# Modulated attention, gated recurrence, top-two experts and a tanh RNN

A Trainium2 kernel in raw Bass, and a series of changes to it. Each change is traced through the code, then its result is given.

The kernel runs attention, a gated recurrence, routed experts, and a shared expert beside an RNN, each as engine programs ordered by semaphores. Attention is pipelined over `ROUNDS = range(-3, B + 1)`: in round `r` the engines work on batches from `r + 4` (normalisation on DVE) back to `r - 1` (projection). Pool rotates queries and keys and forms their low halves, ACT and DVE empty the PSUM banks that the tensor engine fills, and sync moves each batch's max row into `QT`. Alongside these rounds sync loads 40 weight pieces into `raw_piece`, Pool splits each into a high and a low part, and sync stores both to `halves`. The expert stage reads those halves back, with the expert number taken at run time from `which`.

## The inputs

The reference program's inputs, by name, type and shape:

~~~text
x: float32 [16, 256, 256]
cond_1024: float32 [16, 256]
L0_cond_position: float32 [256, 4, 2]
L0_cond_mod_w: float32 [256, 768]
L0_cond_mod_b: float32 [768]
L0_cond_w_qkv: float32 [256, 768]
L0_cond_w_out: float32 [256, 256]
L0_cond_q_norm_w: float32 [16]
L0_cond_k_norm_w: float32 [16]
L1_cond_W_f: float32 [256, 256]
L1_cond_b_f: float32 [256]
L1_cond_W_i: float32 [256, 256]
L1_cond_b_i: float32 [256]
L1_cond_W_h: float32 [256, 256]
L1_cond_b_h: float32 [256]
L2_cond_gate_w: float32 [768, 4]
L2_cond_gate_b: float32 [4]
L2_cond_time_w: float32 [256, 8]
L2_cond_time_b: float32 [8]
L2_cond_ew1: float32 [4, 256, 1024]
L2_cond_eb1: float32 [4, 1024]
L2_cond_ew2: float32 [4, 1024, 256]
L2_cond_eb2: float32 [4, 256]
L2_cond_sw1: float32 [256, 1024]
L2_cond_sb1: float32 [1024]
L2_cond_sw2: float32 [1024, 256]
L2_cond_sb2: float32 [256]
L3_cond_Wx: float32 [256, 256]
L3_cond_Wh: float32 [256, 256]
L3_cond_b: float32 [256]
~~~

## The kernel

This version passes the check below. Parts that the changes do not touch are left out, as marked.

~~~python
import concourse.bass as bass
from concourse import mybir
from contextlib import ExitStack
P = 128
B, T, D = 16, 256, 256
DC = D // P
TC = T // P
HEADS, HD = 16, 16
HP = HEADS // 2
SLOT = 64
NE, F = 4, 1024
FC = F // P
ROT = HD // 2
SEG = [(0, T // 3), (T // 3, 2 * (T // 3)), (2 * (T // 3), T)]
SMALL = [("mod_b", 6), ("b_f", 2), ("b_i", 2), ("b_h", 2), ("eb1", NE * FC), ("sb1", FC), ("eb2", NE * DC),
         ("sb2", DC), ("rnn_b", DC), ("cond", DC * B), ("qk_w", 2 * HD), ("gate_b", NE), ("time_b", 2 * NE),
         ("gate_w", 3 * DC * NE), ("time_w", DC * 2 * NE), ("pos", TC * ROT), ("rnn_b_row", D)]
SMALL_AT, SMALL_W = {}, 0
for _name, _width in SMALL:
    SMALL_AT[_name] = SMALL_W
    SMALL_W += _width
def later(b):
    return not isinstance(b, int) or b > 0
PRIMED = 1
class Steps:
    def __init__(self, eng, sem, base=0):
        self.eng, self.sem, self.base, self.n, self.last = eng, sem, base, 0, None
# ... lines 28 to 33 left out
    def fence(self):
        self.eng.wait_ge(*self.last)
# ... lines 36 to 38 left out
FILLS = [("scores", 0, 0), ("scores_max", 0, 1), ("scores", 1, 0), ("scores_max", 1, 1), ("scores", 2, 0), ("qk_rows", 2, 1),
# ... lines 40 to 43 left out
PLACE = {f[:2]: n for n, f in enumerate(FILLS)}
ROT_BANKS = 3
QUADS = HEADS // 4
def bank_of(kind, j=0):
    return PLACE[kind, j] % ROT_BANKS
def fills_in(r, k, end=None):
    return sum(1 for n, f in enumerate(FILLS[:end]) if n % ROT_BANKS == k and 0 <= r + f[2] < B)
def fills_before(r, kind, j=0):
    n = PLACE[kind, j]
    return sum(fills_in(q, n % ROT_BANKS) for q in range(-3, r)) + fills_in(r, n % ROT_BANKS, n)
def build(nc, x_tok, x_dm, small_in, mod_w, w_qkv, w_out, w_fih, ew1, ew2, sw1, sw2, wx, wh, out):
    fp32, fp32r = mybir.dt.float32, mybir.dt.float32r
    ALU, ACT, AX = mybir.AluOpType, mybir.ActivationFunctionType, mybir.AxisListType
    hold = ExitStack()
    def sb(stack, name, shape, dt=fp32):
        return stack.enter_context(nc.sbuf_tensor(name, shape, dt))
    def ps(stack, name, shape):
        return stack.enter_context(nc.psum_tensor(name, shape, fp32))
    def sem(stack, name):
        return stack.enter_context(nc.semaphore(name))
    with hold:
        XT = sb(hold, "XT", [P, DC, B, T])
# ... lines 66 to 71 left out
        halves = nc.dram_tensor("weight_halves", (NE + 1, 2, P, 2, DC * F), fp32).ap()
        def vec(name, a=None, z=None):
            at = SMALL_AT[name]
            width = dict(SMALL)[name]
            return small[:, at + (a or 0):at + (width if z is None else z)]
        with ExitStack() as early:
            wfih_sb = sb(early, "wfih_sb", [P, DC, 3 * D])
            attention(nc, locals())
            recurrence(nc, locals())
        experts(nc, locals())
def attention(nc, env):
# ... lines 83 to 87 left out
    with st:
# ... lines 89 to 114 left out
        QT = sb(st, "QT", [P, 2, HP, T], fp32r)
        KT = sb(st, "KT", [P, 2, HP, T], fp32r)
# ... lines 117 to 129 left out
        small_in_s, w_in, modw_in, xT_in = (sem(st, n) for n in ("small_in_s", "w_in", "modw_in", "xT_in"))
        x_in = [sem(st, f"x_in{q}") for q in range(4)]
        pool_ready, sig_ready, mod_mm, silu_ready, dve_ready = (
            sem(st, n) for n in ("pool_ready", "sig_ready", "mod_mm", "silu_ready", "dve_ready"))
# ... lines 134 to 150 left out
        def piece(n):
# ... lines 152 to 155 left out
            else:
                src = env["ew2"][e] if e < NE else env["sw2"]
                src = src[2 * q * P:2 * (q + 1) * P].rearrange("(c p) d -> p c d", p=P)
            return src, env["halves"][e, w, :, :, q * PIECE:(q + 1) * PIECE]
        def load_piece(sp, n):
            sp.wait_ge(pieces_split, n - 1) if n >= 2 else sp.wait_ge(mod_mm, 1)
            dst = raw_piece[n % 2]
            if n // 4 % 2:
                dst = dst.rearrange("p (c d) -> p c d", c=2)
            sp.dma_start(dst, piece(n)[0]).then_inc(pieces_in[n % 2], 16)
        def store_piece(sp, n):
            sp.wait_ge(pieces_split, n + 1)
            sp.dma_start(piece(n)[1], wparts[:, n % 2]).then_inc(env["pieces_out"][n % 2], 16)
        def split_piece(pool, n):
            pool.wait_ge(pieces_in[n % 2], 16 * (n // 2 + 1))
            if n >= 2:
                pool.wait_ge(env["pieces_out"][n % 2], 16 * (n // 2))
            nc.gpsimd.tensor_copy(wparts[:, n % 2, 0].bitcast(fp32r), raw_piece[n % 2]).then_inc(piece_hi, 1)
            pool.wait_ge(piece_hi, n + 1)
            nc.gpsimd.tensor_tensor(wparts[:, n % 2, 1].bitcast(fp32r), raw_piece[n % 2], wparts[:, n % 2, 0], ALU.subtract)\
                .then_inc(pieces_split, 1)
        qk_groups = qkraw[:].rearrange("p t (g e) -> p (t g) e", e=HD)
        ROUNDS = range(-3, B + 1)
        def has(r, ahead):
            return 0 <= r + ahead < B
        def await_full(eng, r, kind, j=0):
            eng.wait_ge(full[bank_of(kind, j)], fills_before(r, kind, j) + 1)
        def await_read(eng, r, kind, j=0):
            eng.wait_ge(free[bank_of(kind, j)], fills_before(r, kind, j) + 1)
        def evacuate_qk(eng, copy, r, par, i):
            dst = (QT, KT)[i % 2]
            await_full(eng, r, "qk_rows", i)
            k = bank_of("qk_rows", i)
            copy(dst[:, par, 4 * (i // 2):4 * (i // 2) + 4].rearrange("p h t -> p (h t)"),
                 pR[k][:].rearrange("p s n -> p (s n)")).then_inc(free[k], 1)
        block = st.enter_context(nc.Block())
        @block.sync
        def _(sp):
            x_view = env["x_tok"].rearrange("b (c p) d -> p b c d", p=P)
            sp.dma_start(small[:, :], env["small_in"]).then_inc(small_in_s, 16)
            sp.dma_start(xn[:, 0:4], x_view[:, 0:4]).then_inc(x_in[0], 16)
            sp.dma_start(modw[:], env["mod_w"].rearrange("(c p) n -> p c n", p=P)).then_inc(modw_in, 16)
            sp.dma_start(wqkv[:], env["w_qkv"].rearrange("(c p) n -> p c n", p=P)).then_inc(w_in, 16)
            for q in range(1, 4):
                sp.dma_start(xn[:, 4 * q:4 * q + 4], x_view[:, 4 * q:4 * q + 4]).then_inc(x_in[q], 16)
            sp.dma_start(wout[:], env["w_out"].rearrange("(c p) n -> p c n", p=P)).then_inc(xT_in, 16)
            for c in range(DC):
                sp.dma_start(XT[:, c], env["x_dm"][c * P:(c + 1) * P]).then_inc(xT_in, 16)
            later = env["later_loaded"]
            sp.dma_start(env["wfih_sb"][:], env["w_fih"].rearrange("(c p) n -> p c n", p=P)).then_inc(later, 16)
            def one(r, par):
                if has(r, 1):
                    sp.wait_ge(mrows_read, r + 2)
                    for s in range(2):
                        row = SLOT * s + 3 * HD
                        sp.dma_start(QT[row:row + 1, 1 - par].bitcast(fp32), mT[s * HP:(s + 1) * HP, :].bitcast(fp32))\
                            .then_inc(max_moved, 16)
                for n in range(2 * (r + 3), 2 * (r + 4)):
                    store_piece(sp, n)
                    if n + 2 < PIECES:
                        load_piece(sp, n + 2)
            for n in range(2):
                load_piece(sp, n)
            for r in ROUNDS:
                one(r, r % 2)
            sp.wait_ge(max_moved, 32 * B)
        @block.gpsimd
        def _(pool):
            s = Steps(pool, pool_step)
            s.link(nc.gpsimd.memset(ident[:], 0.0))
            s.op(nc.gpsimd.affine_select(out=ident[:], in_=ident[:], compare_op=ALU.not_equal, fill=1.0, base=0,
                                         pattern=[[-1, P]], channel_multiplier=1))
            s.op(nc.gpsimd.memset(vp[:], 1.0))
            s.op(nc.gpsimd.memset(eps8[:], 1e-8))
            s.op(nc.gpsimd.memset(eps6[:], 1e-6))
            s.link(nc.gpsimd.memset(slots32, 0.0))
            nc.gpsimd.memset(slots32[:, :, 1, :, 3 * HD:3 * HD + 1], 1.0).then_inc(pool_ready, 1)
            pool.wait_ge(pool_ready, 1)
            def one(r, par):
                if has(r, 2):
                    low_parts(r + 2)
                for n in range(2 * (r + 3), 2 * (r + 4)):
                    split_piece(pool, n)
                if has(r, 3):
                    rotate(r + 3)
            def rotate(b):
                s = Steps(pool, pool_step, 6 + 3 * b)
                pool.wait_ge(y_ready, b + 1)
                if b > 0:
                    pool.wait_ge(slots_act, 3 * b)
                    pool.wait_ge(slots_pool, b)
                for q in range(2):
                    s.op(nc.gpsimd.tensor_tensor(
                        yb[:, :, :, :, q::2].rearrange("p t q h j -> p (t q) h j"),
                        y[:, :, :, :, 1 - q:ROT:2].rearrange("p t q h j -> p (t q) h j"),
                        ropeB[:, :, :, :, q].rearrange("p t q j -> p (t q) j").unsqueeze(2)
                        .broadcast_to([P, 2 * TC, HEADS, ROT // 2]), ALU.mult))
                s.link(nc.gpsimd.tensor_tensor(
                    ya[:].rearrange("p t q h e -> p (t q) h e"), y[:].rearrange("p t q h e -> p (t q) h e"),
                    ropeA[:].rearrange("p t q e -> p (t q) e").unsqueeze(2).broadcast_to([P, 2 * TC, HEADS, HD]), ALU.mult))
                yav = ya[:, :, :, :, 0:ROT].rearrange("p t q h j -> p (t q) h j")
                nc.gpsimd.tensor_tensor(yav, yav, yb[:].rearrange("p t q h j -> p (t q) h j"), ALU.add).then_inc(ya_ready, 1)
                assert s.n == 3, s.n
            def low_parts(b):
                pool.wait_ge(hi_ready, b + 1)
                nc.gpsimd.tensor_tensor(slots[:, :, 0, :, HD:2 * HD], ya[:, :, 0], slots32[:, :, 0, :, 0:HD], ALU.subtract).then_inc(half_low, 1)
                nc.gpsimd.tensor_tensor(slots[:, :, 1, :, 2 * HD:3 * HD], ya[:, :, 1], slots32[:, :, 1, :, 0:HD], ALU.subtract)\
                    .then_inc(slots_pool, 1)
            for r in ROUNDS:
                one(r, r % 2)
# ... lines 266 to 333 left out
            def one(r, par):
                if has(r, 0):
                    exponential(r, 0)
                    exponential(r, 1)
                if has(r, -1):
                    save(r - 1, QUADS - 1)
                if has(r, 0):
                    exponential(r, 2)
                if has(r, 1):
                    copy_v(r + 1, 1 - par)
                if has(r, 0):
                    exponential(r, 3)
                if has(r, 3):
                    modulate(r + 3)
                if has(r, 1):
                    evacuate_qk(act, nc.scalar.copy, r, 1 - par, 3)
                if has(r, 0):
                    save(r, 0)
                    exponential(r, 4)
                if has(r, 2):
                    high_parts(r)
                if has(r, 0):
                    exponential(r, 5)
                if has(r, 2):
                    more_high_parts()
                if has(r, 0):
                    save(r, 1)
                if has(r, 3):
                    save_raw(r)
                if has(r, -1):
                    await_full(act, r, "out_rows")
                    k = bank_of("out_rows")
                    nc.scalar.copy(oT[:].rearrange("p c t -> p (c t)"), pR[k][:, 0]).then_inc(free[k], 1)
                if has(r, 0):
                    save(r, 2)
                if has(r, 3):
                    squares(r)
                if has(r, 0):
                    exponential(r, 6)
                if has(r, 1):
                    max_row(r)
                if has(r, 3):
                    root(r + 3)
                if has(r, 2):
                    evacuate_qk(act, nc.scalar.copy, r, par, 1)
                if has(r, 0):
                    exponential(r, 7)
# ... lines 381 to 383 left out
        def _(dve):
            s = Steps(dve, dve_step)
            def inverse_root(s, dst, v, tmp):
# ... lines 387 to 389 left out
                for _ in range(3):
# ... lines 391 to 393 left out
                    s.link(nc.vector.scalar_tensor_tensor(out=dst, in0=tmp, scalar=1.5, in1=dst, op0=ALU.add, op1=ALU.mult))
            def token_norms(a, z):
                n0, n1 = a * TC, z * TC
                for n in range(n0, n1):
                    s.op(nc.vector.bn_stats(stats[:, n], xn[:, n // TC, n % TC]))
                s.fence()
                for n in range(n0, n1):
                    s.op(nc.vector.bn_aggr(mv[:, n], stats[:, n]))
                s.fence()
                v = mv[:, n0:n1, 1]
                s.link(nc.vector.tensor_scalar(v, v, 1e-6, None, ALU.add))
                for _ in inverse_root(s, rstd[:, n0:n1], v, nmr[:, n0:n1]):
                    pass
                s.link(nc.vector.scalar_tensor_tensor(out=nmr[:, n0:n1], in0=mv[:, n0:n1, 0], scalar=-1.0, in1=rstd[:, n0:n1],
                                                      op0=ALU.mult, op1=ALU.mult))
            dve.wait_ge(small_in_s, 16)
            dve.wait_ge(sig_ready, 1)
            nc.vector.tensor_tensor(silu[:].rearrange("p c b -> p (c b)"), sig[:].rearrange("p c b -> p (c b)"),
                                    vec("cond"), ALU.mult).then_inc(silu_ready, 1)
            dve.wait_ge(x_in[0], 16)
            token_norms(0, 4)
            def normalise(b):
                if later(b):
                    dve.wait_ge(x_rows, b)
                for t in range(TC):
                    n = TC * b + t
                    nc.vector.tensor_scalar(xh[:, t], xn[:, bass.ds(b, 1), t].rearrange("p o d -> p (o d)"),
                                            rstd[:, bass.ds(n, 1)], nmr[:, bass.ds(n, 1)], ALU.mult, ALU.add).then_inc(xh_ready, 1)
# ... lines 422 to 442 left out
            ROOT = 4
            def maxima(r, j):
                await_full(dve, r, "scores_max", j)
                k = bank_of("scores_max", j)
                nc.vector.reduce_max(mx[:, :, 2 * j:2 * j + 2].rearrange("p t s -> p s t"),
                                     pR[k][:].rearrange("p s (t k) -> p s t k", t=TC), AX.X).then_inc(free[k], 1)
# ... lines 449 to 457 left out
                k = bank_of("norm_rows")
                heads = pR[k][:].rearrange("p t (h e) -> p (t h) e", e=2 * HD)
                nc.vector.reciprocal(rden[:].rearrange("p t h -> p (t h)"), heads[:, :, HD]).then_inc(norm_step, 1)
                dve.wait_ge(norm_step, r)
                nc.vector.tensor_tensor(o[:].rearrange("p t (h e) -> p (t h) e", e=HD), heads[:, :, 0:HD],
                                        rden[:].rearrange("p t h -> p (t h)").unsqueeze(2)
                                        .broadcast_to([P, TC * HEADS, HD]), ALU.mult).then_inc(free[k], 1)
            def add_projection(r):
                await_full(dve, r, "project")
                dve.wait_ge(xT_in, 48)
                k = bank_of("project")
                for c in range(DC):
                    xv = XT[:, c, r - 1]
                    i = nc.vector.scalar_tensor_tensor(out=xv, in0=pR[k][:, 0, c * T:(c + 1) * T],
                                                       scalar=modT[:, 2 * DC + c, r - 1:r], in1=xv, op0=ALU.mult, op1=ALU.add)
                    i.then_inc(half_projected if c == 0 else free[k], 1)
            normalise(0)
            def one(r, par):
                if has(r, 1):
                    maxima(r, 0)
                    maxima(r, 1)
                    evacuate_qk(dve, nc.vector.tensor_copy, r, 1 - par, 2)
                if has(r, -1):
                    divide(r)
                if has(r, 1):
                    maxima(r, 2)
                    maxima(r, 3)
                    maxima(r, 4)
                    maxima(r, 5)
                if has(r, 4):
                    normalise(r + 4)
                if has(r, 1):
                    maxima(r, 6)
                    maxima(r, 7)
                    negated_maxima(r)
                if has(r, 3):
                    sums_of_squares(r + 3)
                if has(r, -1):
                    add_projection(r)
                if has(r, 3):
                    root_step_of(r + 3)
                if has(r, 2):
                    evacuate_qk(dve, nc.vector.tensor_copy, r, par, 0)
                if has(r, 3):
                    scale_qk(r + 3)
                if r == -3:
                    for q in range(1, 4):
                        dve.wait_ge(x_in[q], 16)
                        token_norms(4 * q, 4 * q + 4)
            def sums_of_squares(b):
                s = Steps(dve, root_step, ROOT * b)
                dve.wait_ge(sq_ready, b + 1)
                s.link(nc.vector.reduce_sum(var[:], sq[:], AX.X), sq_used, b + 1)
                s.op(nc.vector.tensor_scalar(half[:], var[:], -0.5 / HD, -0.5e-6, ALU.mult, ALU.add))
            def root_step_of(b):
                s = Steps(dve, root_step, ROOT * b + 1)
                dve.wait_ge(rs_ready, b + 1)
                s.link(nc.vector.tensor_tensor(newton[:], rs[:], rs[:], ALU.mult))
                s.link(nc.vector.tensor_tensor(newton[:], newton[:], half[:], ALU.mult))
                s.link(nc.vector.scalar_tensor_tensor(out=rs[:], in0=newton[:], scalar=1.5, in1=rs[:], op0=ALU.add, op1=ALU.mult))
                assert s.n == ROOT - 1, s.n
            def scale_qk(b):
                if b > 0:
                    dve.wait_ge(ya_ready, b)
                nc.vector.tensor_tensor(y[:].rearrange("p t q h e -> p (t q h) e"), qk_groups,
                                        rs[:].unsqueeze(2).broadcast_to([P, TC * 2 * HEADS, HD]), ALU.mult).then_inc(y_ready, 1)
            for r in ROUNDS:
                one(r, r % 2)
        @block.tensor
        def _(pe):
# ... lines 528 to 534 left out
            def filling(r, kind, j=0):
                k = bank_of(kind, j)
                if not isinstance(r, int) or fills_before(r, kind, j) > 0:
                    pe.wait_ge(free[k], fills_before(r, kind, j))
                return pR[k], full[k]
            def rows_of_x(b):
                pe.wait_ge(xh_ready, TC * (b + 1))
# ... lines 542 to 581 left out
            def one(r, par):
# ... lines 583 to 598 left out
                def values(r, quad):
# ... lines 600 to 602 left out
                    if later(QUADS * r + quad):
                        pe.wait_ge(oraw_ready, QUADS * r + quad)
                    if quad == QUADS - 1 and has(r, 1):
                        pe.wait_ge(mrows_read, r + 2)
                    if quad == 0 and later(r):
                        pe.wait_ge(mrows_read, r + 1)
                    for c in range(TC):
# ... lines 610 to 646 left out
                def maxima(j):
                    if has(r, 1):
                        if j % 4 == 0:
                            for i in range(j // 2, j // 2 + 2):
                                await_read(pe, r - 1 if i < 2 else r, "qk_rows", i)
                        scores_max(j)
# ... lines 653 to 710 left out
def recurrence(nc, env):
    fp32, ALU, ACT = (env[k] for k in ("fp32", "ALU", "ACT"))
    sb, ps, sem, vec = (env[k] for k in ("sb", "ps", "sem", "vec"))
    XT, eps8, wfih = (env[k] for k in ("XT", "eps8", "wfih_sb"))
    N = 2 * T
    UNITS = B
    st = ExitStack()
    with st:
# ... lines 719 to 738 left out
        def half(v, j):
            return v[:, j * T:(j + 1) * T]
        @block.tensor
        def _(pe):
            pe.wait_ge(env["later_loaded"], 16)
            for n in range(UNITS):
                p, u = n // 2, n % 2
                for g, done in ((1, i_products), (0, f_products), (2, products)):
                    if n >= 2:
                        if g == 1:
                            pe.wait_ge(inverse, n - 1)
                        elif g == 2:
                            pe.wait_ge(new_ready, n - 1)
                    for c in range(DC):
                        i = nc.tensor.matmul(pg[n % 2][:, g], wfih[:, c, g * D + u * P:g * D + (u + 1) * P],
                                             XT[:, c, 2 * p:2 * p + 2], start=(c == 0), stop=(c == DC - 1))
                    i.then_inc(done, 1)
# ... lines 756 to 789 left out
        def _(pool):
            def add_gates(n):
                pool.wait_ge(gates, 3 * (n + 1))
                nc.gpsimd.tensor_tensor(total[:, n % 2], fg[:, n % 2], ie[:, n % 2], ALU.add).then_inc(summed, 1)
            def normalise(n):
                q = n % 2
                pool.wait_ge(inverse, n + 1)
                nc.gpsimd.tensor_tensor(ig[:, q], ig[:, q], inv[:, q], ALU.mult).then_inc(normed, 1)
                nc.gpsimd.tensor_tensor(fg[:, q], fg[:, q], inv[:, q], ALU.mult).then_inc(normed, 1)
            def add_to_x(n):
                p, u, q = n // 2, n % 2, n % 2
                pool.wait_ge(hid_ready, n + 1)
                pool.wait_ge(products, 2 * (p + 1))
                xv = XT[:, u, 2 * p:2 * p + 2]
                nc.gpsimd.tensor_tensor(xv, xv, start[:, q].rearrange("p (j t) -> p j t", j=2), ALU.add).then_inc(added, 1)
                pool.wait_ge(added, 2 * n + 1)
                nc.gpsimd.tensor_tensor(xv, xv, hid[:, q].rearrange("p (j t) -> p j t", j=2), ALU.add).then_inc(added, 1)
            add_gates(0)
            for n in range(UNITS):
                if n + 1 < UNITS:
                    add_gates(n + 1)
                normalise(n)
                if n > 0:
                    add_to_x(n - 1)
            add_to_x(UNITS - 1)
# ... lines 815 to 858 left out
KEPT = [[0, 1, 3], [0, 2, 3], [0, 1, 2, 3]]
CH = 16
NCH = T // CH
PIECE = 512
PIECES = 8 * (NE + 1)
TOP = 2
def experts(nc, env):
# ... lines 866 to 869 left out
    JOBS = TOP * B
    TICKS = JOBS * FC
    RING = 4
    st = ExitStack()
    with st:
# ... lines 875 to 889 left out
                if n >= 2:
                    sp.wait_ge(down, FC * (n - 2) + hi)
                sp.dma_start(w2[:, n % 2, :, lo:hi].bitcast(fp32).rearrange("p v c d -> p v (c d)"),
                             src[:, 1, :, :, lo * D:hi * D].rearrange("o p v n -> p (o v) n")).then_inc(w_in[1][h][n % 2], 16)
        with ExitStack() as routed:
            g = sb(routed, "g", [P, RING, T])
            ghi = sb(routed, "ghi", [P, RING, T], fp32r)
            glo = sb(routed, "glo", [P, RING, T], fp32r)
            segs = sb(routed, "segs", [P, 3, DC, B])
            agg = sb(routed, "agg", [P, 3, DC, B])
            prod = sb(routed, "prod", [P, 3 * DC, B, NE])
            prod2 = sb(routed, "prod2", [P, DC, B, 2 * NE])
            ones = sb(routed, "ones", [P, P])
            earlier = sb(routed, "earlier", [P, NE, NE])
            number = sb(routed, "number", [P, NE])
            lg = sb(routed, "lg", [P, B, NE])
            md = sb(routed, "md", [P, B, 2 * NE])
            red = sb(routed, "red", [P, B])
            gt = sb(routed, "gt", [P, B, NE, NE])
            eq = sb(routed, "eq", [P, B, NE, NE])
            rank = sb(routed, "rank", [P, B, NE])
            sel = sb(routed, "sel", [P, B, TOP, NE])
            tmp = sb(routed, "tmp", [P, B, TOP, NE])
            chosen = sb(routed, "chosen", [P, JOBS])
            which = sb(routed, "which", [P, JOBS], int32)
            we = sb(routed, "we", [P, B, NE])
            cw = sb(routed, "cw", [P, 3, JOBS])
            prod3 = sb(routed, "prod3", [P, JOBS, FC, NE])
            b1 = sb(routed, "b1", [P, JOBS, FC])
            bt = sb(routed, "bt", [P, DC, B, 3])
            ph = [ps(routed, f"ph{q}", [P, 512]) for q in range(RING)]
            py = [ps(routed, f"py{q}", [P, DC, 512]) for q in range(2)]
            pgate, ptime = ph[0][:, 0:B * NE], ph[1][:, 0:B * 2 * NE]
            up_done, gelu_done, hi_done, lo_done, down_done, y_added, y_part = (sem(routed, n) for n in (
                "up_done", "gelu_done", "hi_done", "lo_done", "down_done", "y_added", "y_part"))
            gate_in, gate_mm, exp_in, exp_done, tables, chosen_ready, b1_ready, x_hi, x_split, biased = (
                sem(routed, n) for n in ("gate_in", "gate_mm", "exp_in", "exp_done", "tables", "chosen_ready", "b1_ready", "x_hi",
                                         "x_split", "biased"))
            dve_step = sem(routed, "dve_step3")
            block = routed.enter_context(nc.Block())
            @block.sync
            def _(sp):
                for dst, src in ((wx_sb, "wx"), (wh_sb, "wh")):
                    sp.dma_start(dst[:], env[src].rearrange("(c p) n -> p c n", p=P)).then_inc(wxh_in, 16)
                for q in range(2):
                    sp.wait_ge(env["pieces_out"][q], 16 * (PIECES // 2))
                sp.wait_ge(chosen_ready, 1)
                for n in range(JOBS):
                    e = sp.value_load(which[0:1, n:n + 1], min_val=0, max_val=NE - 1)
                    load_weights(sp, n, halves[bass.ds(e, 1)], up_done, down_done)
                load_weights(sp, JOBS, halves[NE:NE + 1], up_done, down_done)
            @block.gpsimd
            def _(pool):
                nc.gpsimd.memset(ones[:], 1.0).then_inc(tables, 1)
                nc.gpsimd.memset(earlier[:], 0.0).then_inc(tables, 1)
                for e in range(NE):
                    nc.gpsimd.memset(number[:, e:e + 1], float(e)).then_inc(tables, 1)
                pool.wait_ge(tables, 2 + NE)
                for e in range(1, NE):
                    nc.gpsimd.memset(earlier[:, e, 0:e], 1.0).then_inc(tables, 1)
            @block.scalar
            def _(act):
                act.wait_ge(exp_in, 1)
                nc.scalar.activation(lg[:], lg[:], ACT.Exp).then_inc(exp_done, 1)
                act.wait_ge(b1_ready, 1)
                for t in range(TICKS):
                    n, f = t // FC, t % FC
                    act.wait_ge(up_done, t + 1)
                    if t >= RING:
                        act.wait_ge(lo_done, t - RING + 1)
                    nc.scalar.activation(g[:, t % RING], ph[t % RING][:, 0:T], ACT.Gelu_apprx_tanh, bias=b1[:, n, f:f + 1]).then_inc(gelu_done, 1)
            @block.vector
            def _(dve):
# ... lines 963 to 977 left out
                nc.vector.tensor_tensor(prod2[:], silu[:].unsqueeze(3).broadcast_to([P, DC, B, 2 * NE]),
                                        vec("time_w").rearrange("p (k e) -> p k e", e=2 * NE).unsqueeze(2).broadcast_to([P, DC, B, 2 * NE]),
                                        ALU.mult).then_inc(gate_in, 1)
                dve.wait_ge(gate_mm, 1)
                s.op(nc.vector.tensor_tensor(lg[:], pgate.rearrange("p (b e) -> p b e", e=NE),
                                             vec("gate_b").unsqueeze(1).broadcast_to([P, B, NE]), ALU.add))
                s.link(nc.vector.tensor_tensor(md[:], ptime.rearrange("p (b e) -> p b e", e=2 * NE),
                                               vec("time_b").unsqueeze(1).broadcast_to([P, B, 2 * NE]), ALU.add))
                s.link(nc.vector.scalar_tensor_tensor(out=lg[:], in0=md[:, :, 0:NE], scalar=1.0, in1=lg[:], op0=ALU.add, op1=ALU.mult))
# ... lines 987 to 994 left out
                other = lg[:].unsqueeze(2).broadcast_to([P, B, NE, NE])
                s.op(nc.vector.tensor_tensor(gt[:], other, mine, ALU.is_gt))
                s.link(nc.vector.tensor_tensor(eq[:], other, mine, ALU.is_equal))
                dve.wait_ge(tables, 5 + NE)
                s.link(nc.vector.tensor_tensor(eq[:], eq[:], earlier[:].unsqueeze(1).broadcast_to([P, B, NE, NE]), ALU.mult))
                s.link(nc.vector.tensor_tensor(gt[:], gt[:], eq[:], ALU.add))
                s.link(nc.vector.reduce_sum(rank[:], gt[:], AX.X))
                s.op(nc.vector.tensor_scalar(sel[:, :, 0], rank[:], 0.5, None, ALU.is_lt))
                s.link(nc.vector.tensor_scalar(we[:], rank[:], 1.5, None, ALU.is_lt))
                s.link(nc.vector.tensor_tensor(sel[:, :, 1], we[:], sel[:, :, 0], ALU.subtract))
                pairs = sel[:].rearrange("p b k e -> p (b k) e")
                products = tmp[:].rearrange("p b k e -> p (b k) e")
                s.link(nc.vector.tensor_tensor(products, pairs, number[:].unsqueeze(1).broadcast_to([P, JOBS, NE]), ALU.mult))
                s.link(nc.vector.reduce_sum(chosen[:], products, AX.X))
                nc.vector.tensor_copy(which[:], chosen[:]).then_inc(chosen_ready, 1)
                s.op(nc.vector.tensor_tensor(
                    prod3[:], pairs.unsqueeze(2).broadcast_to([P, JOBS, FC, NE]),
                    vec("eb1").rearrange("p (e f) -> p f e", f=FC).unsqueeze(1).broadcast_to([P, JOBS, FC, NE]), ALU.mult))
                s.fence()
                nc.vector.reduce_sum(b1[:], prod3[:], AX.X).then_inc(b1_ready, 1)
                def split_x(b):
                    xv = XT[:, :, b]
# ... lines 1017 to 1061 left out
                def add_y(n):
# ... lines 1063 to 1069 left out
                    for k, (a, z) in enumerate(SEG):
                        i = nc.vector.scalar_tensor_tensor(out=XT[:, :, b, a:z], in0=py[n % 2][:, :, a:z], scalar=cw[:, k, n:n + 1],
                                                           in1=XT[:, :, b, a:z], op0=ALU.mult, op1=ALU.add)
                        i.then_inc(y_part if k < 2 else y_added, 1)
                work = coefficients()
                for t in range(TICKS):
                    n, f = t // FC, t % FC
                    split_hidden(t)
                    if t < FC:
                        next(work, None)
                    if f == 3 and n > 0:
                        add_y(n - 1)
                    if f == 5 and n % TOP == 0 and n // TOP + 1 < B:
                        split_x(n // TOP + 1)
                    if f == 7 and n % TOP == 0:
                        add_biases(n // TOP)
                add_y(JOBS - 1)
            @block.tensor
            def _(pe):
                pe.wait_ge(gate_in, 1)
                pe.wait_ge(tables, 1)
                for k in range(3 * DC):
                    nc.tensor.matmul(pgate, ones[:], prod[:, k].rearrange("p b e -> p (b e)"), start=(k == 0), stop=(k == 3 * DC - 1))
                for k in range(DC):
                    i = nc.tensor.matmul(ptime, ones[:], prod2[:, k].rearrange("p b e -> p (b e)"), start=(k == 0), stop=(k == DC - 1))
                i.then_inc(gate_mm, 1)
                pe.wait_ge(exp_in, 1)
                def up(t):
                    n, f = t // FC, t % FC
                    if t >= RING:
                        pe.wait_ge(gelu_done, t - RING + 1)
                    if f == 0:
                        pe.wait_ge(x_split, n // TOP + 1)
                    if f % (FC // 2) == 0:
                        pe.wait_ge(w_in[0][2 * f // FC][n % 2], 16 * (n // 2 + 1))
                    dst = ph[t % RING][:, 0:T]
                    for k in range(DC):
                        whi, wlo = (w1[:, n % 2, v, k, f * P:(f + 1) * P] for v in range(2))
                        hi, lo = xhi[:, k, n // TOP], xlo[:, k, n // TOP]
                        nc.tensor.matmul(dst, whi, hi, start=(k == 0), stop=False)
                        nc.tensor.matmul(dst, whi, lo, start=False, stop=False)
                        i = nc.tensor.matmul(dst, wlo, hi, start=False, stop=(k == DC - 1))
                    i.then_inc(up_done, 1)
                def down(t):
                    n, f = t // FC, t % FC
                    pe.wait_ge(lo_done, t + 1)
                    if f % (FC // 2) == 0:
                        pe.wait_ge(w_in[1][2 * f // FC][n % 2], 16 * (n // 2 + 1))
                    if f == 0 and n >= 2:
                        pe.wait_ge(y_added, n - 1)
                    hi, lo = ghi[:, t % RING], glo[:, t % RING]
                    for m in range(DC):
                        whi, wlo = (w2[:, n % 2, v, f, m * P:(m + 1) * P] for v in range(2))
                        dst = py[n % 2][:, m, 0:T]
                        nc.tensor.matmul(dst, whi, hi, start=(f == 0), stop=False)
                        nc.tensor.matmul(dst, whi, lo, start=False, stop=False)
                        i = nc.tensor.matmul(dst, wlo, hi, start=False, stop=(f == FC - 1))
                    i.then_inc(down_done, 1)
                for t in range(TICKS + 2):
                    if t < TICKS:
                        up(t)
                    if t >= 2:
                        down(t - 2)
        shared_and_rnn(nc, env, locals())
def shared_and_rnn(nc, env, ex):
# ... lines 1135 to 1138 left out
    N = B * CH
    BUF = TOP * B % 2
    QD = 4
    QW = P // QD
    RING = 3
    PAIRS = T // 2
    ITEMS = 6
    AHEAD, EXTRA, EXTRA_STEPS = 14, 2, 8
    st = ExitStack()
    with st:
# ... lines 1149 to 1155 left out
        glo = sb(st, "glos", [P, RING, N], fp32r)
        ph = [ps(st, f"phs{q}", [P, 512]) for q in range(RING)]
        py = ps(st, "pys", [P, DC, 512])
        pr = [ps(st, f"pr{q}", [P, 512]) for q in range(2)]
        steps = [t[:, 0:DC * QW] for t in pr]
# ... lines 1161 to 1167 left out
        def quad(w, j):
            return w.rearrange("p (k q) -> p k q", q=P)[:, :, QW * j:QW * (j + 1)]
        FFN = 2 * ITEMS * FC
        def step_of(end):
            at = -1
            taken = FFN + AHEAD
            while taken < end:
                at += 1
                taken += quota(at)
            return at
        def quota(k):
            return (5 if k % 2 == 0 else 7) + (EXTRA if k < EXTRA_STEPS else 0)
        def up_step(c, f):
            return step_of(FFN * c + (ITEMS * (f + 1) if f < 3 else 2 * ITEMS * f - ITEMS))
        def down_step(c):
            return step_of(FFN * (c + 1))
        gelus_in, splits_in, adds_in = ({k: [] for k in range(-1, T)} for _ in range(3))
        for c in range(NCH):
# ... lines 1186 to 1191 left out
        def half(k):
            return slice(B * (k % 2), B * (k % 2) + B)
        @block.tensor
        def _(pe):
# ... lines 1196 to 1212 left out
            def ffn(c, xs):
                for n in range(FC + 2):
                    if n < FC:
                        pe.wait_ge(gelu_ok, FC * c + n + 1)
                        for k in range(DC):
                            whi, wlo = (w1[:, BUF, v, k, n * P:(n + 1) * P] for v in range(2))
                            dst = ph[n % RING][:, 0:N]
                            nc.tensor.matmul(dst, whi, xhi[:, k][xs], start=(k == 0), stop=False)
                            yield
# ... lines 1222 to 1227 left out
                    if n >= 2:
                        f = n - 2
                        pe.wait_ge(lo_ok, FC * c + f + RING + 1)
                        if f == 0 and later(c):
                            pe.wait_ge(x_ready, c)
                        hi, lo = ghi[:, f % RING], glo[:, f % RING]
                        for m in range(DC):
                            whi, wlo = (w2[:, BUF, v, f, m * P:(m + 1) * P] for v in range(2))
                            dst = py[:, m, 0:N]
                            nc.tensor.matmul(dst, whi, hi, start=(f == 0), stop=False)
                            yield
# ... lines 1239 to 1263 left out
            for k in range(T):
                recur(k)
                if k % 2 == 0 and k // 2 + 1 < PAIRS:
                    drive(k // 2 + 1)
                for _ in range(quota(k)):
                    next(work, None)
        @block.scalar
        def _(act):
            def recur(k):
                q, s, at = k // CH // 2, k // CH % 2, k % CH
                act.wait_ge(pre_ready, k + 1)
                if at == 0:
                    act.wait_ge(staged_done[s], 2 * PRIMED + 2 * q)
                nc.scalar.activation(hs[:, s, at, :, half(at + 1)], preT[:, k % 2].rearrange("p (c b) -> p c b", c=DC)[:, :, half(k)],
                                     ACT.Tanh).then_inc(h_ready, 1)
            for k in range(-1, T):
                if k >= 0:
                    recur(k)
                for c, f in gelus_in[k]:
                    act.wait_ge(up_ok, FC * c + f + 1)
                    act.wait_ge(lo_ok, FC * c + f + 1)
                    nc.scalar.activation(g[:, f % RING], ph[f % RING][:, 0:N], ACT.Gelu_apprx_tanh,
                                         bias=vec("sb1", f, f + 1)).then_inc(gelu_ok, 1)
        @block.vector
        def _(dve):
# ... lines 1289 to 1296 left out
            def recur(k):
                dve.wait_ge(step_done, k + 1)
                nc.vector.transpose(preT[:, k % 2], steps[k // 2 % 2]).then_inc(pre_ready, 1)
                if k % 2 == 1 and k // 2 + 2 < PAIRS:
                    dve.wait_ge(pre_ready, k + 1)
                    nc.vector.tensor_copy(steps[k // 2 % 2], bias_tile[:]).then_inc(bias_set, 1)
# ... lines 1303 to 1328 left out
        def _(pool):
            nc.gpsimd.memset(hs[:], 0.0).then_inc(zeroed, 1)
            nc.gpsimd.memset(row1[:], 0.0).then_inc(zeroed, 1)
            pool.wait_ge(zeroed, 2)
            nc.gpsimd.memset(row1[0:1, :], 1.0).then_inc(row1_set, 1)
            def stage(q, s):
                pool.wait_ge(h_ready, CH * (2 * q + s + 1) + 1)
                pool.wait_ge(out_done[s], 16 * PRIMED + 16 * q)
                for e in range(2):
                    nc.gpsimd.tensor_tensor(staged[:, s, e::2], xc[:, s, :, e::2].rearrange("p c t b -> p t c b"),
                                            hs[:, s, e::2, :, half(e + 1)], ALU.add).then_inc(staged_done[s], 1)
            with pool.Fori(0, NCH // 2) as i:
                stage(i, 0)
                stage(i, 1)
        @block.sync
        def _(sp):
            for s in range(2):
                sp.sem_inc(staged_done[s], 2 * PRIMED)
                sp.sem_inc(out_done[s], 16 * PRIMED)
            for signal in (gelu_ok, lo_ok, down_ok):
                sp.sem_inc(signal, RING)
            def send(q, s):
                sp.wait_ge(staged_done[s], 2 * PRIMED + 2 * q + 2)
                sp.dma_start(out[bass.ds(2 * q + s, 1)].rearrange("o p n -> p (o n)"), staged[:, s].rearrange("p t c b -> p (t c b)"))\
                    .then_inc(out_done[s], 16)
            with sp.Fori(0, NCH // 2) as i:
                send(i, 0)
                send(i, 1)
            for s in range(2):
                sp.wait_ge(out_done[s], 16 * PRIMED + 16 * (NCH // 2))
_INS = ["x_tok", "x_dm", "small", "mod_w", "w_qkv", "w_out", "w_fih", "ew1", "ew2", "sw1", "sw2", "wx", "wh"]
def kernel(x, cond_1024, L0_cond_position, L0_cond_mod_w, L0_cond_mod_b, L0_cond_w_qkv, L0_cond_w_out,
# ... lines 1361 to 1393 left out
    args = [nc.dram_tensor("in_" + n, arrays[n].shape, mb.dt.from_np(arrays[n].dtype), kind="ExternalInput").ap() for n in _INS]
    out = nc.dram_tensor("out_dm", (NCH, P, DC * B * CH), mb.dt.float32, kind="ExternalOutput").ap()
# ... lines 1396 to 1400 left out
~~~

## The check

Each version is built for the chip and then run in the instruction-level simulator with its race detector on. The run must end, and the outputs must be finite and agree with the reference within bounds. A version can fail by a data race (a PSUM bank conflict among them), a semaphore race, a deadlock, NaN or inf, wrong values, a read of memory that it has not written, or a refusal by the build. The simulator fills memory that was never written with NaN and refuses most reads of bytes that still belong to an earlier tile.

## Change 1, to the kernel above

~~~diff
--- before.py
+++ after.py
@@ -473,6 +473,14 @@
                     i.then_inc(half_projected if c == 0 else free[k], 1)
             normalise(0)
             def one(r, par):
+                if r == -3:
+                    normalise(1)
+                    dve.wait_ge(x_in[1], 16)
+                    dve.wait_ge(x_in[2], 16)
+                    token_norms(4, 12)
+                if r == -2:
+                    dve.wait_ge(x_in[3], 16)
+                    token_norms(12, 16)
                 if has(r, 1):
                     maxima(r, 0)
                     maxima(r, 1)
~~~

The change adds a `normalise(1)` and the `token_norms` of batches 4 to 15 at the head of the first two rounds, keeping the existing calls. Two things are to be checked: whether `token_norms` leaves the `rstd` and `nmr` entries that each `normalise` reads complete and correct, and whether `xh_ready` reaches `TC * (b + 1)` only once `xh` holds batch `b` for `rows_of_x(b)`.

`token_norms(a, z)` covers rows `n0, n1 = a * TC, z * TC`, with `TC` = 2. `token_norms(0, 4)` fills rows 0 to 7 before the rounds, and `normalise(1)` reads rows 2 and 3. The added calls write rows 8 to 31, whose first reader is `normalise(4)` in round 0. Every reader of `rstd` and `nmr` finds its entries complete.

Each `normalise(b)` writes both halves of `xh` and adds 2 to `xh_ready`. In round -3 the new head calls `normalise(1)`, and the kept `if has(r, 4):` calls it again. After the first call `xh_ready` is 4, so `rows_of_x(1)` may read `xh`. The second passes `dve.wait_ge(x_rows, b)` at 1, which covers batch 0's reads only; between the calls DVE waits only for `x_in` and its own steps. Its write to `xh` is unordered against the tensor engine's read of batch 1, which is a data race.

A second fault follows: the repeat leaves `xh_ready` at 6, so `rows_of_x(2)` may start on batch 1. The racing write precedes that sixth increment.

Verdict: it fails with a data race.

Result: the version failed with a data race.

~~~text
RaceCondition: Single-core race (core 0)
WRITE(xh) without proper synchronization with prior op READ(xh) which is PE instruction #21, but this WRITE is only synchronized with PE instructions through #16.
Prior Instruction I-2791 :  PE Matmult wait:S[hT_ready]>=1 out=[dt.float32@pA_set:[[512, 128], [1, 128]]] in=[dt.float32@ident_set:[[128, 128], [1, 128]], dt.float32@xh_set:[[512, 128], [1, 128]]] start_tensor_calc=True stop_tensor_calc=True is_transpose=True tile_size=(128, 128) tile_position=(0, 0) 
[cut]
~~~

## Change 2, to the kernel above

~~~diff
--- before.py
+++ after.py
@@ -174,6 +174,9 @@
             pool.wait_ge(piece_hi, n + 1)
             nc.gpsimd.tensor_tensor(wparts[:, n % 2, 1].bitcast(fp32r), raw_piece[n % 2], wparts[:, n % 2, 0], ALU.subtract)\
                 .then_inc(pieces_split, 1)
+        def pieces_to(r):
+            return max(0, 2 * (r + 1) + min(r + 1, 6))
+        assert pieces_to(B) == PIECES
         qk_groups = qkraw[:].rearrange("p t (g e) -> p (t g) e", e=HD)
         ROUNDS = range(-3, B + 1)
         def has(r, ahead):
@@ -210,7 +213,7 @@
                         row = SLOT * s + 3 * HD
                         sp.dma_start(QT[row:row + 1, 1 - par].bitcast(fp32), mT[s * HP:(s + 1) * HP, :].bitcast(fp32))\
                             .then_inc(max_moved, 16)
-                for n in range(2 * (r + 3), 2 * (r + 4)):
+                for n in range(pieces_to(r - 1), pieces_to(r)):
                     store_piece(sp, n)
                     if n + 2 < PIECES:
                         load_piece(sp, n + 2)
@@ -234,7 +237,7 @@
             def one(r, par):
                 if has(r, 2):
                     low_parts(r + 2)
-                for n in range(2 * (r + 3), 2 * (r + 4)):
+                for n in range(pieces_to(r - 1), pieces_to(r)):
                     split_piece(pool, n)
                 if has(r, 3):
                     rotate(r + 3)
@@ -473,6 +476,14 @@
                     i.then_inc(half_projected if c == 0 else free[k], 1)
             normalise(0)
             def one(r, par):
+                if r == -3:
+                    normalise(1)
+                    dve.wait_ge(x_in[1], 16)
+                    dve.wait_ge(x_in[2], 16)
+                    token_norms(4, 12)
+                if r == -2:
+                    dve.wait_ge(x_in[3], 16)
+                    token_norms(12, 16)
                 if has(r, 1):
                     maxima(r, 0)
                     maxima(r, 1)
@@ -484,7 +495,7 @@
                     maxima(r, 3)
                     maxima(r, 4)
                     maxima(r, 5)
-                if has(r, 4):
+                if r > -3 and has(r, 4):
                     normalise(r + 4)
                 if has(r, 1):
                     maxima(r, 6)
@@ -500,10 +511,6 @@
                     evacuate_qk(dve, nc.vector.tensor_copy, r, par, 0)
                 if has(r, 3):
                     scale_qk(r + 3)
-                if r == -3:
-                    for q in range(1, 4):
-                        dve.wait_ge(x_in[q], 16)
-                        token_norms(4 * q, 4 * q + 4)
             def sums_of_squares(b):
                 s = Steps(dve, root_step, ROOT * b)
                 dve.wait_ge(sq_ready, b + 1)
~~~

The change spreads the weight pieces over the rounds by `pieces_to` on both sync and Pool, and moves `normalise(1)` and the later `token_norms` calls earlier. Two things are to be checked: whether `load_piece`, `split_piece` and `store_piece` can each meet their waits under the new round order, and whether `rstd` and `nmr` for batch `b` are written before `normalise(b)`, which runs once per batch.

`pieces_to` is 0 through round -1, 3 in round 0, 18 in round 5 and 40 in round 16: three pieces in rounds 0 to 5, two in rounds 6 to 16. Pieces 0 and 1 are preloaded. `load_piece(n)` follows `store_piece(n - 2)`, so a round's first two pieces come from the preload or the round before. A third piece needs sync past `sp.wait_ge(mrows_read, r + 2)` in the same round. That row is batch `r + 1`'s, which Pool rotated two rounds earlier; `low_parts(r + 2)` stands before the splits; the `high_parts(r)` it awaits, which also precedes `max_row(r)`, takes batch `r + 2`, rotated one round earlier, and the scores ahead of it use max rows that sync moved in round `r - 1`. The `rotate(r + 3)` held behind the splits needs `scale_qk(r + 3)`, which DVE issues after `negated_maxima(r)`. No circle forms.

`normalise(1)` opens round -3, and `if r > -3 and has(r, 4):` takes batches 2 to 15 in rounds -2 to 11, once each. `token_norms(0, 4)` serves batches 0 to 3. `token_norms(4, 12)` and `token_norms(12, 16)` finish by round -2, before `normalise(4)` in round 0. Sync issues their `x_in` transfers before its rounds, behind no wait.

Verdict: it passes the check.

Result: the version passed the check.

## Change 3, on top of change 2

~~~diff
--- before.py
+++ after.py
@@ -237,7 +237,7 @@
             def one(r, par):
                 if has(r, 2):
                     low_parts(r + 2)
-                for n in range(pieces_to(r - 1), pieces_to(r)):
+                for n in range(2 * (r + 3), 2 * (r + 4)):
                     split_piece(pool, n)
                 if has(r, 3):
                     rotate(r + 3)
~~~

The change returns Pool's `split_piece` loop to two pieces per round from the first round, while sync keeps `pieces_to`. Two things are to be checked: whether every `pieces_in` count that `split_piece` awaits comes from a `load_piece` that sync can reach without needing Pool's later `rotate`, and whether both loops still cover each piece once, in order.

Sync issues `load_piece(0)` and `load_piece(1)` before its rounds, which leaves `pieces_in[0]` at 16. `load_piece(2)` follows `store_piece(0)`. With `pieces_to(-1)` = 0 and `pieces_to(0)` = 3 that lies in sync's round 0, behind `sp.wait_ge(mrows_read, r + 2)` for 1 in round -1 and for 2 in round 0.

Pool now splits pieces 0 and 1 in round -3 and meets `split_piece(2)` in round -2, waiting for `pieces_in[0]` at 32. `rotate(1)` stands behind it, so `ya_ready` stays at 1. The second max row is batch 1's, whose maxima DVE takes in round 0; DVE's round -1 ends in `scale_qk(2)`, which waits for `ya_ready` at 2. ACT also places `high_parts(r)`, for batch `r + 2`, ahead of `max_row(r)`, so in round -1 the high halves of batch 1, which come from Pool's `ya`, hold back even the first max row. Pool waits for sync's load, sync for the max rows, and those for Pool's `rotate(1)`: a deadlock.

Coverage holds: Pool's 20 rounds of two and sync's six of three plus eleven of two both run 0 to 39 in order.

Verdict: it deadlocks.

Result: the version deadlocked.

~~~text
DeadlockException: Deadlock detected!
simulate(): machine quiescent with 18 timeline(s) still parked — deadlock:
  Core 0: ACT waits for PL, PL waits for SP, SP waits for ACT.
  The program has branches, so an instruction said to be still to come may never run.
  Core 0: ACT is stuck at I-706 (EventSemaphore, just before kernel.py:317): ya_ready (Sem135) is 1 and must be >= 2. PL I-320 (TensorTensor, kernel.py:260) would add 1, but comes 10 instructions after I-304, where PL is stuck; 14 more instructions would add to it.
  Core 0: PL is stuck at I-304 (EventSemaphore, just before kernel.py:173): pieces_in0 (Sem150) is 16 and must be >= 32. SP I-76 (DMACopy, kernel.py:165) would add 16, but comes 5 instructions after I-68, where SP is stuck; 18 
~~~

## Change 4, on top of change 2

~~~diff
--- before.py
+++ after.py
@@ -213,7 +213,7 @@
                         row = SLOT * s + 3 * HD
                         sp.dma_start(QT[row:row + 1, 1 - par].bitcast(fp32), mT[s * HP:(s + 1) * HP, :].bitcast(fp32))\
                             .then_inc(max_moved, 16)
-                for n in range(pieces_to(r - 1), pieces_to(r)):
+                for n in range(2 * (r + 3), 2 * (r + 4)):
                     store_piece(sp, n)
                     if n + 2 < PIECES:
                         load_piece(sp, n + 2)
~~~

The change returns sync's `store_piece` and `load_piece` loop to two pieces per round from the first round, while Pool keeps `pieces_to`. Two things are to be checked: whether `load_piece` refills a `raw_piece` half only after its split is done, and whether Pool can raise the `pieces_split` count that `store_piece` awaits without needing `max_moved` transfers that sync issues later.

`load_piece(n)` opens with `sp.wait_ge(pieces_split, n - 1) if n >= 2`. Piece `n - 2` held the same `raw_piece` half, and its split raises `pieces_split` to `n - 1` with the instruction that reads that half last. A refill therefore always follows its split.

Sync's round -3 now begins with `store_piece(0)`, which waits for `pieces_split` at 1. `pieces_to(-1)` is 0, so Pool first calls `split_piece(0)` in round 0, after `low_parts(2)`, which waits for `hi_ready` at 3. The high halves of batch 2 belong to `high_parts(0)`, which ACT reaches in round 0 after `exponential(0, 0)` to `exponential(0, 4)`. Those consume batch 0's scores, whose max enters through rows `SLOT * s + 3 * HD` of `QT`, against the 1.0 that Pool sets in `slots32`.

Those rows are written by the two transfers that add 32 to `max_moved`, first issued in sync's round -1. Sync never leaves round -3. Sync waits for Pool, Pool for ACT, ACT for the scores, and the scores for sync: a deadlock.

Verdict: it deadlocks.

Result: the version deadlocked.

~~~text
DeadlockException: Deadlock detected!
simulate(): machine quiescent with 31 timeline(s) still parked — deadlock:
  core 0 I-1918: parked on SemWait { wait: SyncWait { sync_type: semaphore, id: 145, ant_name: Some("full1"), wait_mode: sem_ge_imm, wait_value: Some(5), wait_reg: None }, receive_overhead_ns: 7 }
  core 0 I-1920: parked on DeviceAcquire { device: Engine { engine: DVE, component: WAIT_STAGE }, role: OTHER, parts: DeviceParts { mask: 65535, mode: 0 } }
  core 0 I-1922: parked on DeviceAcquire { device: Engine { engine: DVE, component: WAIT_STAGE }, role: OTHER, parts: DeviceParts { mask: 65535, mode: 0 } }
  core 0 I-1924: parked on DeviceAcquire { device: Engine { engine: DVE, component: WAIT_STAGE }, role: OTHER, parts: DeviceParts { mask: 65535, mode: 0 } }
[cut]
~~~

## Change 5, on top of change 2

~~~diff
--- before.py
+++ after.py
@@ -511,6 +511,10 @@
                     evacuate_qk(dve, nc.vector.tensor_copy, r, par, 0)
                 if has(r, 3):
                     scale_qk(r + 3)
+                if r == -3:
+                    for q in range(1, 4):
+                        dve.wait_ge(x_in[q], 16)
+                        token_norms(4 * q, 4 * q + 4)
             def sums_of_squares(b):
                 s = Steps(dve, root_step, ROOT * b)
                 dve.wait_ge(sq_ready, b + 1)
~~~

The change restores, at the end of the first round, the loop that runs `token_norms` over batches 4 to 15, beside the earlier calls. Two things are to be checked: whether the `dve_step` counts that `s` waits for stay consistent through the added steps, and whether the rewritten `stats`, `mv`, `rstd` and `nmr` entries hold the right values, ordered against every `normalise` that reads them.

`token_norms` takes its steps through the one object `s = Steps(dve, dve_step)`, which counts steps as the code issues them. Repeated calls raise the increments and the awaited counts together, and `fence` waits on `self.last`. The Trainium skill (VectorE: DVE Perf Modes) says the drain does not make a same-engine read after write safe; here `s.fence()` and `s.link` stand at each dependent step, in the repeat too. The `x_in` waits want 16 from transfers that sync issues before its rounds, so they need nothing from DVE.

Each call starts again from `xn`: `bn_stats` rewrites `stats`, `bn_aggr` rewrites `mv`, so the in-place `1e-6` is added once to a fresh variance. `normalise` writes `xh` and only reads `xn`. The loop covers rows 8 to 31, and round -2 redoes rows 24 to 31 with the same inputs. `normalise(1)`, `normalise(2)` and `normalise(3)` read rows 2 to 7, which are untouched. The first reader of row 8 is `normalise(4)` in round 0, after every rewrite, and each batch is still normalised once.

Verdict: it passes the check.

Result: the version passed the check.
